# A change to a kernel

A Trainium2 kernel in raw Bass. Each change is traced through the code before it is run; then its result is given, and at the end why.

## The inputs

From the reference program:

~~~python
kernel_name = 'mk_gnn_ffn_d1_gnn_r16_c94e8f'
~~~

The reference program's inputs, by name, type and shape:

~~~text
x: float32 [3125, 768]
src: int32 [50000]
dst: int32 [50000]
L0_gnn_W1: float32 [768, 768]
L0_gnn_a_src1: float32 [8, 96]
L0_gnn_a_dst1: float32 [8, 96]
L0_gnn_b1: float32 [768]
L0_gnn_W2: float32 [768, 768]
L0_gnn_a_src2: float32 [1, 768]
L0_gnn_a_dst2: float32 [1, 768]
L0_gnn_b2: float32 [768]
L0_ffn_router_w: float32 [8, 768]
L0_ffn_probe_w: float32 [24, 768]
L0_ffn_router_emb: float32 [8, 24]
L0_ffn_fatigue: float32 [8]
L0_ffn_energy: float32 [8]
L0_ffn_w_fast1: float32 [8, 768, 192]
L0_ffn_w_slow1: float32 [8, 768, 192]
L0_ffn_h_fast1: float32 [8, 768, 192]
L0_ffn_m_gate1: float32 [8]
L0_ffn_b1: float32 [8, 192]
L0_ffn_w_fast2: float32 [8, 192, 768]
L0_ffn_w_slow2: float32 [8, 192, 768]
L0_ffn_h_fast2: float32 [8, 192, 768]
L0_ffn_m_gate2: float32 [8]
L0_ffn_b2: float32 [8, 768]
~~~

## The kernel

This version passes the check below. Parts that the changes do not touch are left out, as marked.

~~~python
import concourse.bass as bass
from concourse import mybir
from contextlib import ExitStack
P = 128
N, C, E = 3125, 768, 50000
NB = -(-N // P)
NP = NB * P
KC = C // P
NT = 392
EP = NT * P
RING = 14
UN = 14
BATCH = 7
AHEAD = 4
WIN = 64
WIN_BITS = 6
GUESS = 0x5f3759df
NW = NP // WIN
# ... lines 19 to 40 left out
US = 7
SCAN_AT = 8
STORES_BEFORE1 = 10
EARLY = 8
OPEN_AT1 = 15
HEADS = (8, 1)
ROW = 776
# ... lines 48 to 51 left out
NE, HID, DR = 8, 192, 24
EH = NE * HID
# ... lines 54 to 56 left out
SB = 5
XB = 4
RB = 7
PLACES = 4
TOP = 2
HB = HID - P
TILES = (TOP * NP + NE * (P - 1)) // P
TU = 3
RW = NE + DR + NE + 1
# ... lines 66 to 68 left out
f32, i32, u32, u16, bf16 = mybir.dt.float32, mybir.dt.int32, mybir.dt.uint32, mybir.dt.uint16, mybir.dt.bfloat16
ALU = mybir.AluOpType
ACT = mybir.ActivationFunctionType
AX = mybir.AxisListType.X
# ... lines 73 to 75 left out
        self.eng, self.sem, self.base, self.n = eng, sem, 0, 0
    def step(self, ins, hold=None):
        self.n += 1
        ins.then_inc(self.sem, 1)
        self.eng.wait_ge(self.sem, self.base + self.n)
        if hold:
            self.eng.sem_inc(hold, 1)
# ... lines 83 to 88 left out
def gnn_ffn(nc, io, out):
    with ExitStack() as ctx:
        def sb(name, shape, dt=f32):
            return ctx.enter_context(nc.sbuf_tensor(name, shape, dt))
        part_sems, parts_run = [], [0]
        ids = sorted(nc.free_semaphores)
        def sem(name):
            half = len(ids) // 2
            assert len(part_sems) < half
            part_sems.append(nc.alloc_semaphore(name=name, num=ids[parts_run[0] % 2 * half + len(part_sems)]))
            return part_sems[-1]
# ... lines 100 to 104 left out
        def dram(name, shape):
            return nc.dram_tensor(name, shape, f32).ap()
# ... lines 107 to 112 left out
        mid_norm = dram("mid_norm", (NP, C))
# ... lines 114 to 117 left out
        spare = big[:, KC * EH + NE * C:KC * NP]
        wg = sb("wg", [P, KC, C])
        ring = sb("ring", [P, 7 * ROW])
        edges = sb("edges", [P, 4 * NT * 8])
        w2b = edges[:, 4 * NT * 8 - NE * C:4 * NT * 8]
        work = sb("work", [P, 2 * ROW + 6 * C])
        at = [0]
        def part(n, of=work):
            at[0] += n
            assert at[0] <= of.shape[1]
            return of[:, at[0] - n:at[0]]
        raw = [part(ROW) for _ in range(2)]
# ... lines 130 to 145 left out
        iota_f = sb("iota_f", [P, P])
        ident = sb("ident", [P, P])
# ... lines 148 to 164 left out
        stats = sb("stats", [P, 12])
# ... lines 166 to 170 left out
        mid_stats = sb("mid_stats", [P, NB, 2])
        slot_idx = sb("slot_idx", [P, TOP, NB], i32)
        tile_exp = sb("tile_exp", [1, TILES + 1], i32)
        acc = ctx.enter_context(nc.psum_tensor("acc", [P, 4, 512], f32))
        tps = ctx.enter_context(nc.psum_tensor("tps", [P, 2, 512], f32))
        mps = ctx.enter_context(nc.psum_tensor("mps", [P, 2, 512], f32))
        narrow = [mps[:, sl % 2, sl // 2 * P:(sl // 2 + 1) * P] for sl in range(SB)]
        bank_user = (1, 3, 2, 2, 2)
        def blocks(eng, body, st=None, steps=0, first=0, last=NB):
# ... lines 180 to 189 left out
        def fives(eng, body, st=None, steps=0):
# ... lines 191 to 196 left out
        def pipelined(eng, stages, st=None, steps=0):
            deepest, turns = max(lag for _, lag in stages), NB // SB
            assert turns * SB == NB
            def place(turn, j):
# ... lines 201 to 214 left out
            for j in range(deepest):
                place(turns, j)
        def attention_weights(st, l, k, j, w, vec, prod):
            H = HEADS[l]
# ... lines 219 to 224 stand in the diff
                @block.sync
                def _(sp):
                    for dst, name in ((src_p, "src_p"), (src_t, "src_t"), (bend, "dst_last")):
                        sp.dma_start(dst[:, :], io[name]).then_inc(misc, 16)
# ... lines 229 to 239 left out
        def features():
            H = HEADS[0]
            L = "_f0"
            in_ld = [sem(f"in{j}" + L) for j in range(RB)]
            sq_in, sq_out, shift_ready, xn_ready, xT_ps, h_ready, lT_ps, lT_ready, al_ps, al_ready, tab_st, w_in, wa_done, chain_v = (
                sem(n + L) for n in ("sq_in", "sq_out", "shift", "xn", "xT_ps", "h", "lT_ps", "lT", "al_ps", "al", "tab_st", "w_in", "wa_done", "dve"))
# ... lines 246 to 248 left out
            has_ready, row_ps, row_copied, open_set, open_in, open_ps = (
                sem(n + L) for n in ("has", "row_ps", "row_copied", "open_set", "open_in", "open_ps"))
            low_in, low_done, low_st, zero_set, zero_st = (sem(n + L) for n in ("low_in", "low_done", "low_st", "zero_set", "zero_st"))
            def cutter(of):
                at = [0]
                def spot(n):
                    at[0] += n
                    assert at[0] <= of.shape[1], (at[0], of.shape)
                    return of[:, at[0] - n:at[0]]
                return spot
# ... lines 259 to 289 left out
                    def load(b):
                        sp.dma_start(rows[b % RB], io["x"][b * P:(b + 1) * P, :]).then_inc(in_ld[b % RB], 16)
# ... lines 292 to 467 left out
                    def transposes(b):
                        pe.wait_ge(xn_ready, b + 1)
                        if b >= 2:
                            pe.wait_ge(h_ready, b - 1)
                        for k in range(KC):
                            m = nc.tensor.transpose(banks[b % 2][:, k // 3, (k % 3) * P:(k % 3 + 1) * P],
                                                    xn[b % 3][:, k * P:(k + 1) * P], ident[:, :])
                        m.then_inc(xT_ps, 1)
# ... lines 476 to 555 left out
        def features_next():
            H = HEADS[0]
            L = "_f1"
# ... lines 559 to 569 left out
            unit_in, unit_hebb, unit_fast = ([sem(f"{n}{h}" + L) for h in range(EARLY)] for n in ("unit_in", "unit_hebb", "unit_fast"))
# ... lines 571 to 574 left out
            def part(name, j):
                return io[name][j:j + 1, :, :].rearrange("a p n -> (a p) n")
# ... lines 577 to 579 left out
                    def load(b):
                        sp.dma_start(rows[b % RB], agg_raw[b * P:(b + 1) * P, :]).then_inc(in_ld[b % RB], 16)
# ... lines 582 to 639 left out
                    def transposes(b):
                        pe.wait_ge(y_ready, b + 1)
                        if b >= 3:
                            pe.wait_ge(h_ready, b - 2)
                        for k in range(KC):
                            m = nc.tensor.transpose(banks[b % 3][:, k // 3, (k % 3) * P:(k % 3 + 1) * P],
                                                    y[b % 3][:, k * P:(k + 1) * P], ident[:, :])
                        m.then_inc(yT_ps, 1)
# ... lines 648 to 700 left out
        def products_scores_first():
            H = HEADS[0]
            L = "_p"
# ... lines 704 to 717 left out
            def spot(n):
                at[0] += n
                assert at[0] <= 3 * EW
                return edges[:, at[0] - n:at[0]]
# ... lines 722 to 956 left out
        def products_scores():
            L = "_q"
# ... lines 959 to 964 left out
            unit_in, unit_hebb, unit_fast, unit_st = ([sem(f"{n}{h}" + L) for h in range(US)] for n in ("unit_in", "unit_hebb", "unit_fast", "unit_st"))
# ... lines 966 to 972 left out
            def spot(n):
                at[0] += n
                assert at[0] <= edges.shape[1]
                return edges[:, at[0] - n:at[0]]
# ... lines 977 to 1004 left out
                    def part(name, j):
                        return io[name][EARLY + j:EARLY + j + 1, :, :].rearrange("a p n -> (a p) n")
# ... lines 1007 to 1026 left out
                    def load(j):
                        if j >= US:
                            sp.wait_ge(unit_st[j % US], j // US * 16)
                        sp.dma_start(unit[j % US], io["w_slow"][EARLY + j:EARLY + j + 1, :, :].rearrange("a p n -> (a p) n")).then_inc(unit_in[j % US], 16)
# ... lines 1031 to 1235 left out
        def aggregate():
            H = HEADS[0]
            L = "_a0"
# ... lines 1239 to 1248 left out
            with nc.Block() as block:
# ... lines 1250 to 1296 left out
                def _(pe):
# ... lines 1298 to 1337 left out
                    with pe.Fori(0, TURNS) as i:
                        pe.load(bits_reg, open_bits[0:1, ds(i, 1)])
                        bits = pe.snap(bits_reg[0], min_val=0, max_val=(1 << UN) - 1)
                        for k in range(0, UN, 2):
# ... lines 1342 to 1346 left out
                            with pe.Else():
                                bank = pe.snap(bank_reg, min_val=0, max_val=1)
# ... lines 1349 to 1357 left out
                def _(act):
                    def next_hot(q):
                        if q < NW:
                            if q >= 3:
                                act.wait_ge(open_mm, q - 1)
                            nc.scalar.activation(next_x[q % 2], hot_open[:, q * WIN:(q + 1) * WIN], ACT.Copy).then_inc(open_ready, 1)
                    act.sem_inc(flushed, 1)
# ... lines 1365 to 1367 left out
                    for b in range(NB):
# ... lines 1369 to 1379 left out
                        act.dma_start(agg_raw[b * P:(b + 1) * P, :], raw[b % 2]).then_inc(st_out[b % 2], 16)
                    for j in range(2):
                        act.wait_ge(st_out[j], 16 * ((NB + 1 - j) // 2))
        def aggregate_rows():
            L = "_a1"
            row_in = [sem(f"row_in{k}" + L) for k in range(RING)]
            hot_ready, open_ready, tile_mm, open_mm, ones_set, table_ready = (
                sem(n + L) for n in ("hot_ready", "open_hot", "tile_mm", "open_mm", "ones", "tile_table"))
# ... lines 1388 to 1394 stand in the diff
                    for j in range(2)]
            bias_ps, row_ps = acc[:, 2:4, 0:C // 2], mps[:, :, 0:C // 2]
            at = [0]
            def spot(n):
                at[0] += n
                assert at[0] <= edges.shape[1]
                return edges[:, at[0] - n:at[0]]
            ex, bias = spot(NT), spot(C)
            xs = [spot(C) for _ in range(XB)]
# ... lines 1404 to 1409 stand in the diff
                    nc.gpsimd.memset(zeros, 0.0).then_inc(zero_set, 1)
                    pool.wait_ge(ones_set, 1)
                    for t in range(NT):
# ... lines 1413 to 1415 left out
                        pool.indirect_dma_start(rows[k][:, 0:C], None, feat_tab[1],
                                                bass.IndirectOffsetOnAxis(ap=src_t[:, t:t + 1], axis=0)).then_inc(row_in[k], 16)
                @block.sync
                def _(sp):
# ... lines 1420 to 1436 stand in the diff
                    st = Steps(dve, chain_v)
                    def halves(x):
                        return x.rearrange("p (c n) -> p c n", c=2)
                    V.tensor_scalar_mul(neg_dst, dst_rel[:, :], -1.0)
                    V.tensor_scalar_mul(neg_ex, ex, -1.0).then_inc(table_ready, 1)
# ... lines 1442 to 1447 stand in the diff
                                dve.wait_ge(open_mm, q - 1)
                            V.tensor_scalar(next_x[q % 2], iota_f[:, 0:WIN], dst_open[:, q:q + 1], ex_open[:, q:q + 1],
                                            ALU.is_equal, ALU.mult).then_inc(open_ready, 1)
                    dve.sem_inc(flushed, 1)
                    next_hot(1)
# ... lines 1453 to 1464 stand in the diff
                            for c in range(WPB):
                                n = CHUNK + ZC if c == WPB - 1 else CHUNK
                                ins = V.tensor_copy(r[w * WIN:(w + 1) * WIN, c * CHUNK:c * CHUNK + n],
                                                    acc[c * WIN:(c + 1) * WIN, q % 2, 0:n])
                            ins.then_inc(flushed, 1)
                            next_hot(q + 3)
# ... lines 1471 to 1479 stand in the diff
                        st.step(V.tensor_scalar(guess, v.bitcast(i32), 1, None, ALU.logical_shift_right))
                        st.step(V.tensor_scalar(guess, guess, -1, GUESS, ALU.mult, ALU.add))
                        y = guess.bitcast(f32)
                        for _ in range(3):
# ... lines 1484 to 1493 stand in the diff
                        row = rows[k]
                        for c in range(WPB):
                            n = CHUNK + ZC if c == WPB - 1 else CHUNK
                            m = nc.tensor.matmul(acc[c * WIN:(c + 1) * WIN, bank, 0:n], hot, row[:, c * CHUNK:c * CHUNK + n],
# ... lines 1498 to 1502 left out
                    for c in range(WPB):
# ... lines 1504 to 1509 stand in the diff
                    pe.reg_mov(bank_reg, 0)
                    def added(i, k, bank):
# ... lines 1512 to 1514 left out
                        sums(onehot[:, k, :], k, bank, False).then_inc(tile_mm, 1)
                    def opened(b, k, bank):
# ... lines 1517 to 1522 stand in the diff
                            added(i, k, 1)
                        with pe.Else():
                            added(i, k, 0)
                        with pe.If(b1 > b0):
                            with pe.Fori(b0 + 1, b1 + 1) as b:
                                pe.reg_mov(bank_reg, b & 1)
                                bank = pe.snap(bank_reg, min_val=0, max_val=1)
# ... lines 1530 to 1533 left out
                    with pe.Fori(0, TURNS) as i:
                        pe.load(bits_reg, open_bits[0:1, ds(i, 1)])
                        bits = pe.snap(bits_reg[0], min_val=0, max_val=(1 << UN) - 1)
                        for k in range(0, UN, 2):
# ... lines 1538 to 1542 left out
                            with pe.Else():
                                bank = pe.snap(bank_reg, min_val=0, max_val=1)
                                with pe.If(bank > 0):
                                    added(i, k, 1)
                                    added(i, k + 1, 1)
# ... lines 1548 to 1555 stand in the diff
                    for i in range(TURNS):
                        for j in range(2):
# ... lines 1558 to 1560 left out
                            for k in range(BATCH):
                                ins = nc.scalar.activation(gaps[j][:, k, :], iota_f[:, 0:WIN], ACT.Abs,
                                                           bias=neg_dst[:, first + k:first + k + 1])
# ... lines 1564 to 1567 left out
                            for k in range(BATCH):
                                ins = nc.scalar.activation(onehot[:, j * BATCH + k, :], gaps[j][:, k, :], ACT.Relu,
                                                           bias=ex[:, first + k:first + k + 1],
                                                           scale=neg_ex[:, first + k:first + k + 1])
                            ins.then_inc(hot_ready, 1)
        slots = wgf[:, 0:3 * TILES].rearrange("p (c t) -> p c t", c=3)
# ... lines 1574 to 1587 stand in the diff
                    at[0] += n
                    assert at[0] <= of.shape[1], (at[0], of.shape)
# ... lines 1590 to 1599 stand in the diff
            nine = spot(4 * NE)
# ... lines 1601 to 1638 stand in the diff
                    sp.wait_ge(b1_in, 16)
                @block.gpsimd
                def _(pool):
                    st = Steps(pool, tick_p)
                    nc.gpsimd.iota(token, pattern=[[P, NB]], base=1, channel_multiplier=1, allow_small_or_imprecise_dtypes=True)
                    st.step(nc.gpsimd.memset(tri, 1.0))
# ... lines 1645 to 1810 stand in the diff
                    st.step(V.tensor_scalar_add(v1[2], v1[1], 1.0))
                    st.step(V.reciprocal(v1[2], v1[2]))
                    V.tensor_copy(gate[0], v1[2])
                    V.tensor_tensor(gate[1], v1[1], v1[2], ALU.mult)
                    dve.wait_ge(rank_ps, 1)
# ... lines 1816 to 1838 left out
                    for n in range(TOP * NB):
                        b, c = n // TOP, n % TOP
                        if n >= PLACES:
                            dve.wait_ge(place_used, n - PLACES + 1)
# ... lines 1843 to 1846 left out
                        ins.then_inc(place_ready, 1)
# ... lines 1848 to 1853 left out
                    dve.wait_ge(place_used, TOP * NB)
# ... lines 1855 to 1860 left out
        def experts():
            L = "_e"
            xT_ps, xT_ready, h_ps, h_used, hid_ready, hT_ps, hT_ready, y_ps, y_ready = (
                sem(n + L) for n in ("xT_ps", "xT_ready", "h_ps", "h_used", "hid", "hT_ps", "hT_ready", "y_ps", "y_ready"))
            x_in = [sem(f"x_in{k}" + L) for k in range(TU)]
            y_st = [[sem(f"y_st{c}{k}" + L) for k in range(TU)] for c in range(2)]
            chain_v, tick_v, y_free = sem("dve" + L), sem("tick_v" + L), sem("y_free" + L)
            W = HID + 1
            at = [0]
            def spot(n):
                at[0] += n
                assert at[0] <= 6 * C
                return edges[:, at[0] - n:at[0]]
# ... lines 1874 to 1913 left out
                    def transposes(t, k, turn):
                        pe.wait_ge(x_in[k], turn * 16 + 16)
                        pe.wait_ge(xT_ready, t + 1)
                        for c in range(KC):
                            m = nc.tensor.transpose(tps[:, c // 3, (c % 3) * P:(c % 3 + 1) * P],
                                                    x_rows[k][:, c * P:(c + 1) * P], ident[:, :])
                        m.then_inc(xT_ps, 1)
# ... lines 1921 to 2035 left out
    src, dst = np.asarray(inputs["src"]), np.asarray(inputs["dst"])
    src = np.concatenate([src, np.zeros(EP - E, src.dtype)])
    dst = np.concatenate([dst, np.full(EP - E, NP - 1, dst.dtype)])
# ... lines 2039 to 2053 left out
    for name, part in (("w_fast", "w_fast"), ("w_slow", "w_slow"), ("w_hebb", "h_fast")):
# ... lines 2055 to 2068 left out
    io = {k: nc.dram_tensor("in_" + k, a.shape, mybir.dt.from_np(a.dtype), kind="ExternalInput").ap()
          for k, a in arrays.items()}
# ... lines 2071 to 2074 left out
~~~

## The check

Each version is built for the chip and then run in the instruction-level simulator with its race detector on. The run must end, and the outputs must be finite and agree with the reference within bounds. A version can fail by a data race, a semaphore race, a deadlock, NaN or inf, wrong values, a read of memory that it has not written, or a refusal by the build. The simulator fills memory that was never written with NaN and refuses most reads of bytes that still belong to an earlier tile.

## Change 1, to the kernel above

~~~diff
--- before.py
+++ after.py
@@ -219,6 +219,12 @@
             st.step(nc.vector.tensor_tensor(prod, w, vec, ALU.mult))
             st.step(nc.vector.tensor_reduce(wa[:, ds(k, 1), j * H:(j + 1) * H].rearrange("p a h -> p (a h)"),
                                             prod.rearrange("p (h c) -> p h c", h=H), AX, ALU.add))
+        at[0] = 0
+        rw = part(KC * RW, spare).rearrange("p (k n) -> p k n", k=KC)
+        const8, gain = part(NE, spare), part(NE, spare)
+        logits = part(NB * RW, spare).rearrange("p (b n) -> p b n", b=NB)
+        KEPT = at[0]
+        assert KEPT + 2 * C <= spare.shape[1]
         def setup():
             misc, made = sem("setup_in"), sem("setup_pool")
             with nc.Block() as block:
@@ -1388,7 +1394,10 @@
             flushed, zero_set, batch_mm, apart = (sem(n + L) for n in ("flushed", "zero_set", "batch_mm", "apart"))
             chain_v, bias_in, norm_ready = (sem(n + L) for n in ("dve", "bias_in", "norm_ready"))
             x_in = [sem(f"x_in{j}" + L) for j in range(XB)]
-            norm_st = [sem(f"norm_st{j}" + L) for j in range(XB)]
+            norm_st, out_st = sem("norm_st" + L), [sem(f"out_st{j}" + L) for j in range(2)]
+            x_used, row_ready, xT_ps, xT_ready, lg_ps, lg_ready = (
+                sem(n + L) for n in ("x_used", "row", "xT_ps", "xT_ready", "lg_ps", "lg_ready"))
+            const_in, emb_ready, k_ps, k_ready = (sem(n + L) for n in ("const_in", "emb_ready", "k_ps", "k_ready"))
             guess = open_tile[:, :]
             neg_dst, neg_ex = big[:, 0:NT], big[:, NT:2 * NT]
             gaps = [big[:, 2 * NT + j * BATCH * WIN:2 * NT + (j + 1) * BATCH * WIN].rearrange("p (t n) -> p t n", t=BATCH)
@@ -1404,6 +1413,14 @@
             part = spot(1)
             rows = msg_rows + [spot(ROW) for _ in range(RING - len(msg_rows))]
             assert at[0] <= 2 * NT * 8
+            at[0] = 2 * NT * 8
+            emb_all, emb_tmp, emb8, probe, embT, fat, sq8 = (spot(n) for n in (NE * DR, NE * DR, DR, C, NE, NE, DR))
+            v9, half9 = spot(NE + 1), spot(NE + 1)
+            guess9 = spot(NE + 1).bitcast(i32)
+            emb_ps, probe_ps = mps[:, 0, 3 * P:3 * P + NE], mps[:, 1, 3 * P:3 * P + KC * NE]
+            nr, xT_flat = spare[:, KEPT:KEPT + C], spare[:, KEPT + C:KEPT + 2 * C]
+            xTs = xT_flat.rearrange("p (k n) -> p k n", k=KC)
+            lg_place = tps[:, 0, 3 * P:3 * P + RW]
             with nc.Block() as block:
                 @block.gpsimd
                 def _(pool):
@@ -1420,17 +1437,29 @@
                     sp.dma_start(bias, io["b2g"].partition_broadcast(P)).then_inc(bias_in, 16)
                     def load(b):
                         if b >= XB:
-                            sp.wait_ge(norm_st[b % XB], b // XB * 16)
+                            sp.wait_ge(x_used, b - XB + 1)
                         sp.dma_start(xs[b % XB], io["x"][b * P:(b + 1) * P, :]).then_inc(x_in[b % XB], 16)
+                    for dst, src in ((emb_all, io["emb"].rearrange("a b -> (a b)").partition_broadcast(P)),
+                                     (emb8[0:NE, :], io["emb"]), (probe[0:DR, :], io["probe_w"]),
+                                     (fat, io["fatigue"].partition_broadcast(P)), (const8, io["energy"].partition_broadcast(P)),
+                                     (rw[:, :, 0:NE + DR], io["route_wT"].rearrange("(k p) n -> p k n", p=P))):
+                        sp.dma_start(dst, src).then_inc(const_in, 16)
                     for b in range(XB - 2):
                         load(b)
                     for b in range(NB):
                         if b + XB - 2 < NB:
                             load(b + XB - 2)
-                        sp.wait_ge(norm_ready, b + 1)
-                        sp.dma_start(mid_norm[b * P:(b + 1) * P, :], xs[b % XB]).then_inc(norm_st[b % XB], 16)
-                    for j in range(XB):
-                        sp.wait_ge(norm_st[j], 16 * ((NB - 1 - j) // XB + 1))
+                        sp.wait_ge(row_ready, b + 1)
+                        for c in range(2):
+                            half = raw[b % 2][:, c * (C // 2):(c + 1) * (C // 2)]
+                            sp.dma_start(out[c][b * P:(b + 1) * P, :], half).then_inc(out_st[b % 2], 16)
+                            if b == 0:
+                                sp.dma_start(out[c][NP:NP + P, :], half).then_inc(out_st[0], 16)
+                        sp.wait_ge(norm_ready, 2 * b + 4)
+                        sp.dma_start(mid_norm[b * P:(b + 1) * P, :], nr).then_inc(norm_st, 16)
+                    sp.wait_ge(norm_st, 16 * NB)
+                    for j in range(2):
+                        sp.wait_ge(out_st[j], 32 * ((NB + 1 - j) // 2) + 32 * (j == 0))
                 @block.vector
                 def _(dve):
                     V = nc.vector
@@ -1442,6 +1471,9 @@
                     for k in range(RING):
                         ins = V.memset(rows[k][:, C:ROW], 1.0)
                     ins.then_inc(ones_set, 1)
+                    V.memset(xT_flat, 0.0).then_inc(xT_ready, 4)
+                    V.memset(nr, 0.0).then_inc(norm_ready, 2)
+                    dve.sem_inc(lg_ready, 6)
                     def next_hot(q):
                         if q < NW:
                             if q >= 3:
@@ -1453,12 +1485,46 @@
                     next_hot(2)
                     dve.wait_ge(bias_in, 16)
                     st.step(V.tensor_copy(bias_ps, halves(bias)))
+                    def constants():
+                        V.memset(rw[:, :, RW - 1:RW], 1.0 / C)
+                        V.memset(v9[:, NE:NE + 1], 1.0)
+                        dve.wait_ge(const_in, 16 * 6)
+                        V.tensor_tensor(sq8[0:NE, :], emb8[0:NE, :], emb8[0:NE, :], ALU.mult)
+                        st.step(V.tensor_tensor(emb_tmp, emb_all, emb_all, ALU.mult))
+                        V.tensor_reduce(v9[0:NE, NE:NE + 1], sq8[0:NE, :], AX, ALU.add)
+                        st.step(V.tensor_reduce(v9[:, 0:NE], emb_tmp.rearrange("p (e d) -> p e d", e=NE), AX, ALU.add))
+                        st.step(V.tensor_scalar(guess9, v9.bitcast(i32), 1, None, ALU.logical_shift_right))
+                        st.step(V.tensor_scalar(guess9, guess9, -1, GUESS, ALU.mult, ALU.add))
+                        y = guess9.bitcast(f32)
+                        for _ in range(3):
+                            st.step(V.tensor_tensor(half9, y, v9, ALU.mult))
+                            st.step(V.tensor_tensor(half9, half9, y, ALU.mult))
+                            st.step(V.tensor_scalar(half9, half9, -0.5, 1.5, ALU.mult, ALU.add))
+                            st.step(V.tensor_tensor(y, y, half9, ALU.mult))
+                        st.step(V.tensor_tensor(v9, v9, y, ALU.mult))
+                        st.step(V.tensor_scalar_max(half9[0:NE, 0:1], v9[0:NE, NE:NE + 1], 1e-12))
+                        st.step(V.reciprocal(half9[0:NE, 0:1], half9[0:NE, 0:1]))
+                        V.tensor_scalar(emb8[0:NE, :], emb8[0:NE, :], half9[0:NE, 0:1], 0.02, ALU.mult, ALU.mult).then_inc(emb_ready, 1)
+                        V.tensor_scalar(gain, v9[:, 0:NE], 0.02, 0.02, ALU.mult, ALU.add)
+                        st.step(V.tensor_scalar(fat, fat, -0.1, None, ALU.mult))
+                        st.step(V.scalar_tensor_tensor(const8, const8, 0.1, fat, ALU.mult, ALU.add))
+                        dve.wait_ge(k_ps, 1)
+                        V.tensor_copy(embT[0:DR, :], emb_ps[0:DR, :]).then_inc(emb_ready, 1)
+                        dve.wait_ge(k_ps, 2)
+                        V.tensor_copy(rw[:, :, NE + DR:RW - 1], probe_ps.rearrange("p (k e) -> p k e", k=KC)).then_inc(k_ready, 1)
+                    def turned(b):
+                        dve.wait_ge(xT_ps, b + 2)
+                        V.tensor_copy(xT_flat.rearrange("p (a n) -> p a n", a=2), tps[:, :, 0:3 * P]).then_inc(xT_ready, 2)
+                    def logits_out(b):
+                        dve.wait_ge(lg_ps, b + 3)
+                        V.tensor_copy(logits[:, b, :], lg_place).then_inc(lg_ready, 2)
                     def summed(b):
                         x, r, z, s = xs[b % XB], raw[b % 2], raw[b % 2][:, C:C + 1], mid_stats[:, b, :]
                         dve.wait_ge(x_in[b % XB], b // XB * 16 + 16)
-                        if b > 0:
-                            dve.wait_ge(norm_ready, b)
-                        st.step(V.tensor_tensor(row_ps, halves(x), bias_ps, ALU.add))
+                        st.step(V.tensor_tensor(row_ps, halves(x), bias_ps, ALU.add), x_used)
+                        dve.wait_ge(norm_ready, 2 * b + 2)
+                        if b >= 2:
+                            dve.wait_ge(out_st[b % 2], 32 * (b // 2) + 32 * (b % 2 == 0))
                         for w in range(WPB):
                             q = b * WPB + w
                             dve.wait_ge(open_mm, q + 2)
@@ -1471,9 +1537,11 @@
                         dve.wait_ge(flushed, (b + 1) * WPB + 1)
                         st.step(V.tensor_scalar_add(z, z, 1e-16))
                         st.step(V.reciprocal(z, z))
-                        st.step(V.scalar_tensor_tensor(row_ps, halves(r[:, 0:C]), z, row_ps, ALU.mult, ALU.add))
-                        V.bn_stats(stats[:, 0:6], row_ps[:, 0, :])
-                        st.step(V.bn_stats(stats[:, 6:12], row_ps[:, 1, :]))
+                        st.step(V.scalar_tensor_tensor(halves(r[:, 0:C]), halves(r[:, 0:C]), z, row_ps, ALU.mult, ALU.add), row_ready)
+                        if b > 0:
+                            turned(b - 1)
+                        V.bn_stats(stats[:, 0:6], r[:, 0:C // 2])
+                        st.step(V.bn_stats(stats[:, 6:12], r[:, C // 2:C]))
                         st.step(V.bn_aggr(s, stats[:, :]))
                         v = s[:, 1:2]
                         st.step(V.tensor_scalar_add(v, v, LN_EPS))
@@ -1484,10 +1552,18 @@
                             st.step(V.scalar_tensor_tensor(part, y, v, y, ALU.mult, ALU.mult))
                             st.step(V.tensor_scalar(part, part, -0.5, 1.5, ALU.mult, ALU.add))
                             st.step(V.tensor_tensor(y, y, part, ALU.mult))
-                        V.tensor_tensor(v, v, y, ALU.mult)
-                        V.tensor_scalar(halves(x), row_ps, s[:, 0:1], y, ALU.subtract, ALU.mult).then_inc(norm_ready, 1)
+                        dve.wait_ge(xT_ps, b + 1)
+                        if b > 0:
+                            dve.wait_ge(norm_st, 16 * b)
+                        V.tensor_scalar(nr, r[:, 0:C], s[:, 0:1], y, ALU.subtract, ALU.mult).then_inc(norm_ready, 2)
+                        if b > 1:
+                            logits_out(b - 2)
+                    constants()
                     for b in range(NB):
                         summed(b)
+                    turned(NB - 1)
+                    logits_out(NB - 2)
+                    logits_out(NB - 1)
                 @block.tensor
                 def _(pe):
                     def sums(hot, k, bank, start):
@@ -1504,6 +1580,25 @@
                         m = nc.tensor.matmul(acc[c * WIN:(c + 1) * WIN, 0, 0:CHUNK + ZC], zeros[:, 0:WIN], zeros, start=True, stop=True,
                                              skip_group_check=True)
                     m.then_inc(open_mm, 1)
+                    pe.wait_ge(emb_ready, 1)
+                    nc.tensor.transpose(emb_ps[0:DR, :], emb8[0:NE, :], ident[0:NE, 0:NE]).then_inc(k_ps, 1)
+                    pe.wait_ge(emb_ready, 2)
+                    for k in range(KC):
+                        m = nc.tensor.matmul(probe_ps[:, k * NE:(k + 1) * NE], probe[0:DR, k * P:(k + 1) * P], embT[0:DR, :],
+                                             start=True, stop=True)
+                    m.then_inc(k_ps, 1)
+                    pe.wait_ge(k_ready, 1)
+                    def router(q):
+                        pe.wait_ge(xT_ready, q)
+                        pe.wait_ge(lg_ready, q)
+                        for k in range(KC):
+                            m = nc.tensor.matmul(lg_place, xTs[:, k, :], rw[:, k, :], start=(k == 0), stop=(k == KC - 1))
+                        m.then_inc(lg_ps, 1)
+                    def transposes(q):
+                        pe.wait_ge(norm_ready, q)
+                        for k in range(KC):
+                            m = nc.tensor.transpose(tps[:, k // 3, (k % 3) * P:(k % 3 + 1) * P], nr[:, k * P:(k + 1) * P], ident[:, :])
+                        m.then_inc(xT_ps, 1)
                     bits_reg = [pe.alloc_register("bits1")]
                     regs = [pe.alloc_register(f"open1_{j}") for j in range(3)]
                     bank_reg = pe.alloc_register("bank1")
@@ -1517,6 +1612,9 @@
                         pe.wait_ge(open_ready, b)
                         pe.wait_ge(flushed, b)
                         sums(next_x[bank], k, bank, True).then_inc(open_mm, 1)
+                        if bank == 0:
+                            router(b)
+                            transposes(b)
                     def single(i, k, b0, b1):
                         bank = pe.snap(bank_reg, min_val=0, max_val=1)
                         with pe.If(bank > 0):
@@ -1548,8 +1646,15 @@
                                 with pe.Else():
                                     added(i, k, 0)
                                     added(i, k + 1, 0)
-                    nc.tensor.matmul(tps[0:32, 0, 0:1], iota_f[:, 0:32], iota_f[:, 0:1], start=True, stop=True,
+                    pe.wait_ge(xT_ready, NW)
+                    pe.wait_ge(lg_ready, NW)
+                    nc.tensor.matmul(tps[0:32, 1, 400:401], iota_f[:, 0:32], iota_f[:, 0:1], start=True, stop=True,
                                      skip_group_check=True).then_inc(open_mm, 1)
+                    router(NW)
+                    transposes(NW)
+                    router(NW + 2)
+                    transposes(NW + 2)
+                    router(NW + 4)
                 @block.scalar
                 def _(act):
                     act.wait_ge(table_ready, 1)
@@ -1574,14 +1679,9 @@
         b1_all = wgf[:, 200:200 + EH]
         def route():
             L = "_r"
-            mid_ready, mid_st = sem("mid_ready" + L), [sem(f"mid_st{j}" + L) for j in range(RB)]
-            const_in, in_ld, unit_in = sem("const_in" + L), [sem(f"in{j}" + L) for j in range(RB)], sem("unit_in" + L)
-            xT_ps, xT_ready, rt_ps, rt_ready = (sem(n + L) for n in ("xT_ps", "xT_ready", "rt_ps", "rt_ready"))
-            chain_v, k_ready, k_ps = (sem(n + L) for n in ("dve", "k_ready", "k_ps"))
-            g_sq, g_rt, g_d, g_e, sel_ready, rank_ps, emb_sq, emb_rt, emb_ready = (
-                sem(n + L) for n in ("g_sq", "g_rt", "g_d", "g_e", "sel", "rank_ps", "emb_sq", "emb_rt", "emb_ready"))
-            tri_set, tick_p, b1_in, lT_ps, lT_ready, place_ready, place_used, place_done = (
-                sem(n + L) for n in ("tri_set", "tick_p", "b1_in", "lT_ps", "lT_ready", "place", "place_used", "place_done"))
+            unit_in, chain_v = sem("unit_in" + L), sem("dve" + L)
+            g_sq, g_rt, g_d, g_e, sel_ready, rank_ps = (sem(n + L) for n in ("g_sq", "g_rt", "g_d", "g_e", "sel", "rank_ps"))
+            tri_set, tick_p, b1_in, place_ready, place_used = (sem(n + L) for n in ("tri_set", "tick_p", "b1_in", "place", "place_used"))
             def cutter(of):
                 at = [0]
                 def spot(n):
@@ -1590,10 +1690,6 @@
                     return of[:, at[0] - n:at[0]]
                 return spot
             spot = cutter(edges[:, 0:4 * NT * 8 - NE * C])
-            emb_all, emb_tmp, emb8, probe, embT = spot(NE * DR), spot(NE * DR), spot(DR), spot(C), spot(NE)
-            fat, norm8, n8, const8, gain = spot(NE), spot(NE), spot(8), spot(NE), spot(NE)
-            rw = spot(KC * RW).rearrange("p (k n) -> p k n", k=KC)
-            logits = spot(NB * RW).rearrange("p (b n) -> p b n", b=NB)
             v3 = [spot(NB * NE).rearrange("p (b n) -> p b n", b=NB) for _ in range(5)]
             v1 = [spot(NB) for _ in range(5)]
             idx = spot(NB * NE).bitcast(u32).rearrange("p (b n) -> p b n", b=NB)
@@ -1601,38 +1697,19 @@
             token, gate = spot(NB), [spot(NB) for _ in range(TOP)]
             slot_lo, slot_hi = ([spot(NB) for _ in range(TOP)] for _ in range(2))
             sqp = spot(NB * DR).rearrange("p (b n) -> p b n", b=NB)
-            rows, xs, featx = cutter(ring), cutter(work), cutter(spare)
-            nrm, xTs = [rows(C) for _ in range(RB)], [featx(C).rearrange("p (k n) -> p k n", k=KC) for _ in range(SB)]
+            xs = cutter(work)
             tri, ones = xs(P), xs(P)
-            logits_T = [xs(P)[0:RW, :] for _ in range(2)]
             hot_lo, hot_hi = [xs(P) for _ in range(PLACES)], [xs(2 * TILES) for _ in range(PLACES)]
             texp, tcmp = xs(TILES + 1), xs(TILES * NE)
-            banks, places = [acc[:, 0:2, :], acc[:, 2:4, :]], [mps[:, j, 0:RW] for j in range(2)]
-            places_T = [tps[0:RW, j, 0:P] for j in range(2)]
             slots_ps = tps[:, 0, 0:2 * TILES]
-            emb_ps, probe_ps = mps[:, 0, 3 * P:3 * P + NE], mps[:, 1, 3 * P:3 * P + KC * NE]
             with nc.Block() as block:
                 @block.sync
                 def _(sp):
-                    def load(b):
-                        sp.dma_start(nrm[b % RB], mid_norm[b * P:(b + 1) * P, :]).then_inc(in_ld[b % RB], 16)
                     def unit(j):
                         place, at = (big, j) if j < W1_UNITS + NE else (w2b, j - W1_UNITS - NE)
                         sp.dma_start(place[:, at * C:(at + 1) * C],
                                      unit_sum[j:j + 1, :, :].rearrange("a p n -> (a p) n")).then_inc(unit_in, 16)
-                    load(0)
-                    load(1)
-                    for dst, src in ((emb_all, io["emb"].rearrange("a b -> (a b)").partition_broadcast(P)),
-                                     (emb8[0:NE, :], io["emb"]), (probe[0:DR, :], io["probe_w"]),
-                                     (fat, io["fatigue"].partition_broadcast(P)), (const8, io["energy"].partition_broadcast(P)),
-                                     (rw[:, :, 0:NE + DR], io["route_wT"].rearrange("(k p) n -> p k n", p=P))):
-                        sp.dma_start(dst, src).then_inc(const_in, 16)
-                    for b in range(2, RB):
-                        load(b)
                     sp.dma_start(b1_all, io["b1"].partition_broadcast(P)).then_inc(b1_in, 16)
-                    for b in range(RB, NB):
-                        sp.wait_ge(mid_st[b % RB], b // RB * 32 + 32 * (b % RB == 0))
-                        load(b)
                     for j in range(UNITS):
                         unit(j)
                     sp.wait_ge(unit_in, 16 * UNITS)
@@ -1645,166 +1722,51 @@
                     nc.gpsimd.affine_select(out=tri, in_=tri, compare_op=ALU.is_gt, fill=0.0, base=0,
                                             pattern=[[1, P]], channel_multiplier=-1)
                     nc.gpsimd.memset(ones, 1.0).then_inc(tri_set, 1)
-                    pool.wait_ge(const_in, 16 * 6)
-                    nc.gpsimd.memset(rw[:, :, RW - 1:RW], 1.0 / C).then_inc(tri_set, 1)
                 @block.tensor
                 def _(pe):
-                    def transposes(b):
-                        pe.wait_ge(in_ld[b % RB], b // RB * 16 + 16)
-                        if b >= 2:
-                            pe.wait_ge(xT_ready, b - 1)
-                        for k in range(KC):
-                            m = nc.tensor.transpose(banks[b % 2][:, k // 3, (k % 3) * P:(k % 3 + 1) * P],
-                                                    nrm[b % RB][:, k * P:(k + 1) * P], ident[:, :])
-                        m.then_inc(xT_ps, 1)
-                    def router(b):
-                        pe.wait_ge(xT_ready, b + 1)
-                        if b >= 2:
-                            pe.wait_ge(lT_ready, b - 1)
-                        for k in range(KC):
-                            m = nc.tensor.matmul(places_T[b % 2], rw[:, k, :], xTs[b % SB][:, k, :], start=(k == 0), stop=(k == KC - 1))
-                        m.then_inc(lT_ps, 1)
-                    def router_back(b):
-                        pe.wait_ge(lT_ready, b + 1)
-                        if b >= 2:
-                            pe.wait_ge(rt_ready, b - 1)
-                        nc.tensor.transpose(places[b % 2], logits_T[b % 2], ident[0:RW, 0:RW]).then_inc(rt_ps, 1)
-                    transposes(0)
-                    transposes(1)
-                    pe.wait_ge(emb_ready, 1)
-                    nc.tensor.transpose(emb_ps[0:DR, :], emb8[0:NE, :], ident[0:NE, 0:NE]).then_inc(k_ps, 1)
-                    pe.wait_ge(emb_ready, 2)
-                    for k in range(KC):
-                        m = nc.tensor.matmul(probe_ps[:, k * NE:(k + 1) * NE], probe[0:DR, k * P:(k + 1) * P], embT[0:DR, :],
-                                             start=True, stop=True)
-                    m.then_inc(k_ps, 1)
-                    pe.wait_ge(k_ready, 1)
-                    pe.wait_ge(tri_set, 2)
-                    for b in range(NB):
-                        router(b)
-                        if b + 2 < NB:
-                            transposes(b + 2)
-                        if b > 0:
-                            router_back(b - 1)
-                    router_back(NB - 1)
-                    pe.wait_ge(sel_ready, NB // SB)
-                    pe.wait_ge(rt_ready, NB)
+                    pe.wait_ge(tri_set, 1)
+                    pe.wait_ge(sel_ready, 1)
                     nc.tensor.matmul(mps[:, 0, 0:NB * NE], tri, v3[4].rearrange("p b n -> p (b n)"), start=True, stop=True)
                     nc.tensor.matmul(mps[:, 1, 0:NB * NE], ones, v3[4].rearrange("p b n -> p (b n)"), start=True,
                                      stop=True).then_inc(rank_ps, 1)
-                    pe.wait_ge(lT_ready, NB)
                     for n in range(TOP * NB):
                         pe.wait_ge(place_ready, n + 1)
                         nc.tensor.matmul(slots_ps, hot_lo[n % PLACES], hot_hi[n % PLACES], start=(n == 0),
                                          stop=(n == TOP * NB - 1)).then_inc(place_used, 1)
                 @block.scalar
                 def _(act):
-                    act.wait_ge(emb_sq, 1)
-                    nc.scalar.activation(norm8, norm8, ACT.Sqrt)
-                    nc.scalar.activation(n8[0:NE, 0:1], n8[0:NE, 0:1], ACT.Sqrt).then_inc(emb_rt, 1)
-                    def rows_out(b):
-                        act.wait_ge(xT_ps, b + 1)
-                        if b >= SB:
-                            act.wait_ge(lT_ps, b - SB + 1)
-                        nc.scalar.activation(xTs[b % SB].rearrange("p (a k) n -> p a (k n)", a=2), banks[b % 2][:, :, 0:3 * P],
-                                             ACT.Copy).then_inc(xT_ready, 1)
-                    def router_turned(b):
-                        act.wait_ge(lT_ps, b + 1)
-                        if b >= 2:
-                            act.wait_ge(rt_ps, b - 1)
-                        nc.scalar.activation(logits_T[b % 2], places_T[b % 2], ACT.Copy).then_inc(lT_ready, 1)
-                    def router_out(b):
-                        act.wait_ge(rt_ps, b + 1)
-                        nc.scalar.activation(logits[:, b:b + 1, :].rearrange("p a n -> p (a n)"), places[b % 2],
-                                             ACT.Copy).then_inc(rt_ready, 1)
-                    def probe_norms(g):
-                        act.wait_ge(g_sq, g + 1)
-                        v = v1[0][:, g * SB:(g + 1) * SB]
-                        nc.scalar.activation(v, v, ACT.Sqrt).then_inc(g_rt, 1)
-                    def middle(b):
-                        nc.scalar.activation(nrm[b % RB], nrm[b % RB], ACT.Identity, bias=mid_stats[:, b, 0:1],
-                                             scale=mid_stats[:, b, 1:2]).then_inc(mid_ready, 1)
-                    def middle_out(b):
-                        act.wait_ge(mid_ready, b + 1)
-                        for c in range(2):
-                            act.dma_start(out[c][b * P:(b + 1) * P, :], nrm[b % RB][:, c * (C // 2):(c + 1) * (C // 2)]
-                                          ).then_inc(mid_st[b % RB], 16)
-                    for b in range(2):
-                        rows_out(b)
-                        middle(b)
-                    for b in range(NB):
-                        router_turned(b)
-                        if b + 2 < NB:
-                            rows_out(b + 2)
-                            middle(b + 2)
-                        middle_out(b)
-                        if b == 0:
-                            for c in range(2):
-                                act.dma_start(out[c][NP:NP + P, :], nrm[0][:, c * (C // 2):(c + 1) * (C // 2)]).then_inc(mid_st[0], 16)
-                        if b > 0:
-                            router_out(b - 1)
-                        if b > SB and b % SB == 1:
-                            probe_norms(b // SB - 1)
-                    router_out(NB - 1)
-                    probe_norms(NB // SB - 1)
+                    act.wait_ge(g_sq, 1)
+                    nc.scalar.activation(v1[0], v1[0], ACT.Sqrt).then_inc(g_rt, 1)
                     act.wait_ge(g_d, 1)
                     nc.scalar.activation(v1[1], v1[1], ACT.Exp).then_inc(g_e, 1)
-                    for j in range(RB):
-                        act.wait_ge(mid_st[j], 32 * ((NB - 1 - j) // RB + 1 + (j == 0)))
                 @block.vector
                 def _(dve):
                     st = Steps(dve, chain_v)
                     V = nc.vector
-                    dve.wait_ge(const_in, 16 * 6)
-                    st.step(V.tensor_tensor(emb_tmp, emb_all, emb_all, ALU.mult))
-                    V.tensor_reduce(norm8, emb_tmp.rearrange("p (e d) -> p e d", e=NE), AX, ALU.add)
-                    st.step(V.tensor_tensor(sqp[0:NE, 0, :], emb8[0:NE, :], emb8[0:NE, :], ALU.mult))
-                    V.tensor_reduce(n8[0:NE, 0:1], sqp[0:NE, 0, :], AX, ALU.add).then_inc(emb_sq, 1)
-                    st.step(V.tensor_scalar(fat, fat, -0.1, None, ALU.mult))
-                    st.step(V.scalar_tensor_tensor(const8, const8, 0.1, fat, ALU.mult, ALU.add))
-                    dve.wait_ge(emb_rt, 1)
-                    V.tensor_scalar(gain, norm8, 0.02, 0.02, ALU.mult, ALU.add)
-                    st.step(V.tensor_scalar_max(n8[0:NE, 0:1], n8[0:NE, 0:1], 1e-12))
-                    st.step(V.reciprocal(n8[0:NE, 0:1], n8[0:NE, 0:1]))
-                    V.tensor_scalar(emb8[0:NE, :], emb8[0:NE, :], n8[0:NE, 0:1], 0.02, ALU.mult, ALU.mult).then_inc(emb_ready, 1)
-                    dve.wait_ge(k_ps, 1)
-                    V.tensor_copy(embT[0:DR, :], emb_ps[0:DR, :]).then_inc(emb_ready, 1)
-                    dve.wait_ge(k_ps, 2)
-                    V.tensor_copy(rw[:, :, NE + DR:RW - 1], probe_ps.rearrange("p (k e) -> p k e", k=KC)).then_inc(k_ready, 1)
                     wide = lambda v, n: v.unsqueeze(2).to_broadcast([P, n, NE])
                     row = lambda v, n: v.unsqueeze(1).to_broadcast([P, n, NE])
-                    def squares(g):
-                        own = slice(g * SB, (g + 1) * SB)
-                        pr = logits[:, own, NE:NE + DR]
-                        dve.wait_ge(rt_ready, (g + 1) * SB)
-                        st.step(V.tensor_tensor(sqp[:, own, :], pr, pr, ALU.mult))
-                        V.tensor_reduce(v1[0][:, own], sqp[:, own, :], AX, ALU.add).then_inc(g_sq, 1)
-                        st.step(V.tensor_tensor(v3[0][:, own, :], logits[:, own, 0:NE], row(const8, SB), ALU.add))
-                        st.step(V.tensor_tensor(v3[1][:, own, :], row(gain, SB), wide(logits[:, own, RW - 1], SB), ALU.mult))
-                        st.step(V.tensor_tensor(v3[0][:, own, :], v3[0][:, own, :], v3[1][:, own, :], ALU.add))
-                    def chosen(g):
-                        own = slice(g * SB, (g + 1) * SB)
-                        dve.wait_ge(g_rt, g + 1)
-                        st.step(V.tensor_scalar_max(v1[0][:, own], v1[0][:, own], 1e-12))
-                        st.step(V.reciprocal(v1[0][:, own], v1[0][:, own]))
-                        st.step(V.tensor_tensor(v3[1][:, own, :], logits[:, own, NE + DR:RW - 1], wide(v1[0][:, own], SB), ALU.mult))
-                        st.step(V.tensor_tensor(v3[0][:, own, :], v3[0][:, own, :], v3[1][:, own, :], ALU.add))
-                        for b in range(g * SB, (g + 1) * SB):
-                            ins = V.max(v3[2][:, b, :], v3[0][:, b, :])
-                        st.step(ins)
-                        for b in range(g * SB, (g + 1) * SB):
-                            ins = V.max_index(idx[:, b, :], v3[2][:, b, :], v3[0][:, b, :])
-                        st.step(ins)
-                        st.step(V.tensor_copy(v3[3][:, own, :], idx[:, own, :]))
-                        for c in range(TOP):
-                            ins = V.tensor_tensor(v3[c][:, own, :], row(iota_f[:, 0:NE], SB), wide(v3[3][:, own, c], SB), ALU.is_equal)
-                        st.step(ins)
-                        V.tensor_tensor(v3[4][:, own, :], v3[0][:, own, :], v3[1][:, own, :], ALU.add).then_inc(sel_ready, 1)
-                    for g in range(NB // SB):
-                        if g > 0:
-                            chosen(g - 1)
-                        squares(g)
-                    chosen(NB // SB - 1)
+                    pr = logits[:, :, NE:NE + DR]
+                    st.step(V.tensor_tensor(sqp, pr, pr, ALU.mult))
+                    V.tensor_reduce(v1[0], sqp, AX, ALU.add).then_inc(g_sq, 1)
+                    V.tensor_tensor(v3[0], logits[:, :, 0:NE], row(const8, NB), ALU.add)
+                    st.step(V.tensor_tensor(v3[1], row(gain, NB), wide(logits[:, :, RW - 1], NB), ALU.mult))
+                    st.step(V.tensor_tensor(v3[0], v3[0], v3[1], ALU.add))
+                    dve.wait_ge(g_rt, 1)
+                    st.step(V.tensor_scalar_max(v1[0], v1[0], 1e-12))
+                    st.step(V.reciprocal(v1[0], v1[0]))
+                    st.step(V.tensor_tensor(v3[1], logits[:, :, NE + DR:RW - 1], wide(v1[0], NB), ALU.mult))
+                    st.step(V.tensor_tensor(v3[0], v3[0], v3[1], ALU.add))
+                    for b in range(NB):
+                        ins = V.max(v3[2][:, b, :], v3[0][:, b, :])
+                    st.step(ins)
+                    for b in range(NB):
+                        ins = V.max_index(idx[:, b, :], v3[2][:, b, :], v3[0][:, b, :])
+                    st.step(ins)
+                    st.step(V.tensor_copy(v3[3], idx))
+                    for c in range(TOP):
+                        ins = V.tensor_tensor(v3[c], row(iota_f[:, 0:NE], NB), wide(v3[3][:, :, c], NB), ALU.is_equal)
+                    st.step(ins)
+                    V.tensor_tensor(v3[4], v3[0], v3[1], ALU.add).then_inc(sel_ready, 1)
                     V.tensor_tensor(v1[1], v3[2][:, :, 1], v3[2][:, :, 0], ALU.subtract).then_inc(g_d, 1)
                     st.step(V.memset(v1[4], 1.0))
                     dve.wait_ge(g_e, 1)
~~~

### Trace

1. The hunks, in order.
- Top: `rw`, `const8`, `gain`, `logits` move into `spare`.
- `aggregate_rows` semaphores: single `norm_st`, `out_st[2]`, `x_used`, `row_ready`, `xT_ps`, `xT_ready`, `lg_ps`, `lg_ready`, `const_in`, `emb_ready`, `k_ps`, `k_ready`.
- Buffers: constants cut from `edges` at `2*NT*8`; `nr`, `xT_flat` in `spare`; `emb_ps`, `probe_ps` in `mps`; `lg_place` in `tps` bank 0.
- SP: six constant loads, stores of `raw` to `out`, of `nr` to `mid_norm`.
- DVE: memsets with starting counts, `constants`, `turned`, `logits_out`, reworked `summed`.
- PE: embedding transpose, probe matmuls, `router`, `transposes`, moved dummy matmul, tail.
- `route`: block pipeline removed, routing done once over all NB blocks.

2. Numbers. NB = 25, NP = 3200, NW = 50, KC = 6, RW = 41. The definition of WPB is left out; P/WIN gives 2. `spare` = 19200 − (9216 + 6144) = 3840 columns. KEPT = 246 + 16 + 1025 = 1287, and 1287 + 1536 = 2823 ≤ 3840. The `edges` constants take 1243 columns from 6272, inside 12544. `probe_ps` is columns 384:432, `lg_place` 384:425, each inside one bank.

3. Can the starting counts be built? `then_inc(xT_ready, 4)`, `then_inc(norm_ready, 2)` and later steps of 2 come from VectorE. The Trainium skill, "Trainium Kernel Development and Optimization", lists compute semaphores as incrementing by 1. The builder's handling of a larger count is not printed, so a refusal stays possible and untraced.

4. Which q does PE pass? `opened(b, ...)` waits `open_ready >= b`, `flushed >= b`, with `bank_reg = b & 1`. `open_ready` first rises with `next_hot(1)`, and `flushed` = 1 + windows flushed. The tail starts at NW = 50, so bank 0 gives q = 2, 4, …, 48, then 50, 52, 54. That makes 27 routers and 26 transposes.

5. `xT_ready` = 4 + 2·(turned count). `router(q)` waits q: q = 2 and 4 read the zero memset; q = 6 follows `turned(0)`; q = 54 needs 4 + 50 = 54. So `router(2b+6)` is block b. `lg_ps` after `router(q)` is q/2, which is b + 3 for block b, matching `dve.wait_ge(lg_ps, b + 3)`. `lg_ready` = 6 + 2·count; `router(8)` needs `logits_out(0)`, `router(54)` needs `logits_out(23)` = 54. The counts agree at both ends.

6. `norm_ready` = 2 + 2·(blocks normalised). `transposes(2)` reads the zeroed `nr`; `transposes(2b+4)` reads block b and lifts `xT_ps` to b + 2, which `turned(b)` waits for. SP waits `2 * b + 4` as well. The rewrite of `nr` in `summed(b)` waits `xT_ps >= b + 1` (block b−1 transposed; for b = 0 the dummy) and `norm_st >= 16 * b`. Only one `mid_norm` store is ever in flight, because store b needs `norm_ready` 2b + 4, which follows that wait.

7. Does `xT_flat` get overwritten under a router? `turned(b)` waits for `transposes(2b+4)`, which PE issues after `router(2b+4)`, the reader of block b−1. Matmuls complete in program order, so that increment covers the read. Conversely `transposes(2b+6)` overwrites `tps` after the wait `xT_ready >= 2b+6` inside `router(2b+6)`, that is after `turned(b)`.

8. Bank 0 of `tps` holds both `lg_place` and transposes. The Trainium skill, "PSUM — Partial Sum Buffer", makes any two engines on one bank and quadrant a collision, even on disjoint columns. Two pairs are tested.
- `turned(b)` against `router(2b+4)`: ordered by step 7; against `router(2b+6)`: ordered by `xT_ready`.
- `logits_out(b)` against `transposes(2b+6)`, which follows the router it waits for. In `summed(b+2)` the wait `xT_ps >= b + 3` comes first, and that count is `transposes(2b+6)`. The next PE write, `router(2b+8)`, waits `lg_ready >= 2b+8`. For b = 0: `xT_ps >= 3`, then `router(8)` waits 8.
- Tail: `logits_out(23)` follows `turned(24)` (`xT_ps >= 26`, `transposes(52)`); `logits_out(24)` waits `lg_ps >= 27`.
- The dummy matmul in bank 1 waits `xT_ready >= 50` (`turned(22)`); `turned(23)` waits `xT_ps >= 25`, from `transposes(50)`, behind it.

The router's `start=True` clears bits only; its six matmuls run unbroken.

9. Is there a cycle? `summed(b)` needs `open_mm >= 2b+3`, reached by `opened(2b+2)`'s sums, issued before its router. `turned(b-1)` needs `transposes(2b+2)`, behind `router(2b+2)`, which needs `turned(b-2)` and `logits_out(b-3)`, both in `summed(b-1)`, plus `norm_ready` 2b + 2 from the same. For b = 24, `open_mm >= 51` comes from the dummy, needing `logits_out(21)` and `turned(22)` from `summed(23)`. `constants()` needs `k_ps`; PE reaches it with no wait on `summed`. SP `load(b+2)` needs `x_used >= b − 1`, given earlier. Every wait points backwards.

10. `raw` against its stores. Block 0 adds 64 to `out_st[0]`, others 32. `summed(2)` waits 64, `summed(3)` 32, `summed(24)` 416 = 32·12 + 32. Final totals 448 and 384 match SP's waits. The next stores on a slot wait `row_ready`, which follows that DVE wait, so no partial count meets it. `x_used` and `row_ready` rise through `hold`, after `wait_ge` on completion.

11. Same-engine reads on DVE. The Trainium skill, "VectorE: DVE Perf Modes", says a read after a write there needs a semaphore.
- `bn_stats` reads of `r` in block b against the flush copies of block b+2: the new self-wait `norm_ready >= 2b + 6` in `summed(b+2)` covers earlier DVE work.
- `constants`: each unstepped instruction is covered by a following step. The `v9` column memset is covered by the `emb_tmp` step. `gain` is finished by the `fat` step. The `rw` memset precedes `k_ready`.
- `probe_ps` lies in `mps` bank 1 beside `row_ps`; DVE waits `k_ps >= 2` before `summed(0)`. The transpose into bank 0 and the copy out are ordered by `k_ps` and `emb_ready`.
- `route`: `v3[0]` is covered by the step on `v3[1]`; `sqp` is not rewritten. `v1[1]` reads `v3[2]`, stepped earlier. The later DVE readers of `v3[0]` to `v3[3]` lie partly in lines left out.

12. First writers. `rw` columns 0:32 come by DMA, 32:40 by the probe copy, 40 by memset. `logits` gets all 25 blocks. `v9` is fully written: columns 0:8 reduced, column 8 set to 1.0. `mid_stats[:, b, 1]` now holds variance rather than deviation; its printed reader `middle` is removed. `out` now gets r·z + x + bias directly, the value `middle` rebuilt. The logits matmul with `xTs` stationary yields [128, 41], the layout the old double transpose gave. A zero embedding norm aside, the Newton root is finite.

13. Overlap of `spare` and upper `edges` with this phase's other buffers. `gaps` end at column 784 + 896 = 1680 of `big`, far below 15360. Where `onehot`, `next_x`, `zeros` and `msg_rows` are cut, and whether `x` has rows to 3200, is left out.

14. Weighing. No fault follows from the printed lines. The riskiest new access is `logits_out` reading `tps` bank 0 while PE transposes into it, closed by `dve.wait_ge(xT_ps, b + 1)` and `pe.wait_ge(lg_ready, q)`. Remaining doubts are increments above 1, unseen buffer placement and an unordered same-engine pair. The forecast is a pass.

Verdict before the run: it passes the check (chance of passing: 66 in 100).

### Result

The version passed the check. It also gave the right result on a Trainium2 chip.

## Why change 1 passed

A near version failed with a data race:

~~~text
PsumBankConflict: PSUM bank conflict (core 0): PE WRITE(tps) and the earlier DVE READ(tps) both use PSUM bank 5, partitions 0-31, and nothing orders them: the earlier instruction is DVE instruction #2381 and engine PE is only synchronized with DVE instructions through #2377.
Prior Instruction I-13361 : DVE TensorCopy out=[dt.float32@big_set+17415:[[19200, 128], [1, 768]]] in=[dt.float32@tps_set:[[1024, 128], [512, 2], [1, 384]]]  update:S[xT_ready_a1]+=2
[cut]
~~~

From that version to this one:

~~~diff
--- before.py
+++ after.py
@@ -1647,4 +1647,6 @@
                                     added(i, k, 0)
                                     added(i, k + 1, 0)
+                    pe.wait_ge(xT_ready, NW)
+                    pe.wait_ge(lg_ready, NW)
                     nc.tensor.matmul(tps[0:32, 1, 400:401], iota_f[:, 0:32], iota_f[:, 0:1], start=True, stop=True,
                                      skip_group_check=True).then_inc(open_mm, 1)
~~~

The deciding rule stands in the Trainium skill, "PSUM — Partial Sum Buffer": two engines on one bank and quadrant collide even on disjoint columns, so they need a semaphore.

The weak place is the dummy matmul into `tps[0:32, 1, 400:401]`. In the earlier kernel no printed line of `aggregate_rows` besides the dummy touched `tps`. Now `turned` reads `tps[:, :, 0:3 * P]`, both banks.

The message names bank 5 of `tps`. In allocation order `acc` takes banks 0 to 3, so bank 5 is `tps[:, 1]`. The offset 17415 = 15360 + 1287 + 768 is `xT_flat`, so I-13361 is a `turned` copy. The PE instruction is cut, but partitions 0-31 fit the dummy, and it is the only PE write that the two added waits newly order, since `router(NW)` behind it already makes the same waits. The copy is `turned(22)`: `router(48)` has already waited for `turned(21)` through `xT_ready >= 48`, and `turned(23)` comes after the dummy. It is released by `transposes(48)` and issued in `summed(23)` after the flush that meets PE's wait `flushed >= 49`, so nothing put it before the dummy.

`pe.wait_ge(xT_ready, NW)` closes this: 50 = 4 + 2·23, which is reached when `turned(22)` completes. `turned(23)` needs `xT_ps >= 25` from `transposes(50)`, which follows the dummy. `pe.wait_ge(lg_ready, NW)` is met by `logits_out(21)`, later still on DVE. No version with only one of the two waits is shown.

The trace in hindsight. Step 8 decided it: its last item closes the pair that failed in the near version, through `xT_ready >= 50`. Step 14 ranked `logits_out` in bank 0 as riskiest and left the dummy in bank 1 unnamed. Step 3's doubt is settled: the Trainium skill lists compute increments as 1, while the message prints `S[xT_ready_a1]+=2` and the version gave the right result on the chip. Steps 4 and 9 rested on an inferred WPB = 2 and on left-out lines around `opened`. Steps 11 and 13 left the later readers of `v3[0]` to `v3[3]` and buffer placement open; the pass shows no race or wrong value there.

To carry over. When a change gives a PSUM tensor a new VectorE reader, list every TensorE write into the same bank and quadrant, including a dummy matmul kept only to raise a semaphore, and find the wait that orders each one against the last such read. Disjoint columns do not separate them.
